# A change to a kernel

A Trainium2 kernel in Tile for eight cores. Each change is traced through the code before it is run; then its result is given, and at the end why.

## The inputs

From the reference program:

~~~python
kernel_name = 'mk_seq_preln_d1_jaxref_r8_a76617'
~~~

The reference program's inputs, by name, type and shape, before any split over the cores:

~~~text
L0_attn_x: bfloat16 [8, 512, 128]
L0_attn_Wq: bfloat16 [128, 128]
L0_attn_bq: bfloat16 [128]
L0_attn_Wk: bfloat16 [128, 128]
L0_attn_bk: bfloat16 [128]
L0_attn_Wv: bfloat16 [128, 128]
L0_attn_bv: bfloat16 [128]
L0_attn_Wo: bfloat16 [128, 128]
L0_attn_bo: bfloat16 [128]
L0_attn_head_mask: bfloat16 [16]
L0_ffn_Wfc_s: bfloat16 [128, 512]
L0_ffn_bfc_s: bfloat16 [512]
L0_ffn_Wproj_s: bfloat16 [512, 128]
L0_ffn_bproj_s: bfloat16 [128]
L0_ffn_Wr: bfloat16 [128, 8]
L0_ffn_Wfc: bfloat16 [8, 128, 512]
L0_ffn_bfc: bfloat16 [8, 512]
L0_ffn_Wproj: bfloat16 [8, 512, 128]
L0_ffn_bproj: bfloat16 [8, 128]
~~~

## The kernel

This version passes the check below.

~~~python
import concourse.bass as bass
import concourse.tile as tile
from concourse import mybir
import numpy as np
import ml_dtypes
from concourse.masks import make_identity
_N_CORES = 8
F32 = mybir.dt.float32
BF16 = mybir.dt.bfloat16
I32 = mybir.dt.int32
U32 = mybir.dt.uint32
ALU = mybir.AluOpType
ACT = mybir.ActivationFunctionType
PSUM = bass.MemoryType.PSUM
H, D, C = 16, 8, 128
T = 512
NT = 4
E = 8
NE = E + 1
HID = 512
EPS = 1e-5
SCALE = 1.0 / (8.0 ** 0.5)
SHIFT = 64.0 / SCALE
(O_ID, O_INDK, O_INDQ, O_BLK, O_PERM, O_GM, O_KM, O_QC, O_KC) = (
    0, 128, 256, 768, 896, 1024, 1028, 1032, 1033)
N_CONST = 1034
def _constants():
    p = np.arange(128)
    a = np.zeros((128, N_CONST), np.float32)
    a[p, O_ID + p] = 1.0
    h, d = p // 8, p % 8
    g, j = h // 4, h % 4
    a[p, O_INDK + 32 * j + g] = 1.0
    a[p, O_INDQ + 128 * g + 32 * j + 8] = -0.5
    r = p % 32
    a[p[r < 4], O_BLK + (p - r + 8)[r < 4]] = 1.0
    a[p, O_PERM + 32 * j + d] = 1.0
    for k in range(4):
        a[g == k, O_GM + k] = 1.0
        a[r == k, O_KM + k] = -0.5
    a[r == 8, O_QC] = SHIFT
    a[r == 8, O_KC] = 1.0
    return a.astype(ml_dtypes.bfloat16)
def input_shard_spec():
    return {"L0_attn_x": (("core_a", "core_b", "hbm"), None, None)}
def kernel(tc, ins, outs):
    nc = tc.nc
    out = outs[0][:, :, :]
    ins = {k: v[tuple(slice(None) for _ in v.shape)] for k, v in ins.items()}
    x = ins["L0_attn_x"]
    Wfc, Wproj = ins["L0_ffn_Wfc"], ins["L0_ffn_Wproj"]
    consts_t = nc.inline_tensor(_constants(), name="consts_t")
    consts = consts_t[:, :]
    with (
        tc.tile_pool(name="const", bufs=1) as cst,
        tc.tile_pool(name="work", bufs=1) as wk,
        tc.tile_pool(name="ptile", bufs=6) as pp,
        tc.tile_pool(name="htile", bufs=4) as hp,
        tc.tile_pool(name="small", bufs=2) as sm,
        tc.tile_pool(name="psS", bufs=3, space=PSUM) as psS,
        tc.tile_pool(name="psA", bufs=2, space=PSUM) as psA,
    ):
        x_sb = cst.tile([128, NT, C], BF16, name="x_sb")
        nc.sync.dma_start(out=x_sb[:], in_=x[0].rearrange("(p n) c -> p n c", n=NT))
        cb = cst.tile([128, N_CONST], BF16, name="cb")
        nc.scalar.dma_start(out=cb[:], in_=consts)
        wnat = cst.tile([128, 4, C], BF16, name="wnat")
        for i, nm in enumerate(("Wq", "Wk", "Wv", "Wo")):
            eng = nc.scalar if i < 2 else nc.sync
            eng.dma_start(out=wnat[:, i, :], in_=ins["L0_attn_" + nm][:, :])
        bqk = cst.tile([128, 2], BF16, name="bqk")
        nc.gpsimd.dma_start(out=bqk[:, 0:1], in_=ins["L0_attn_bq"].rearrange("(p o) -> p o", o=1))
        nc.gpsimd.dma_start(out=bqk[:, 1:2], in_=ins["L0_attn_bk"].rearrange("(p o) -> p o", o=1))
        bv_b = cst.tile([128, C], BF16, name="bv_b")
        nc.sync.dma_start(out=bv_b[:], in_=ins["L0_attn_bv"].partition_broadcast(128))
        bo_b = cst.tile([128, C], BF16, name="bo_b")
        nc.sync.dma_start(out=bo_b[:], in_=ins["L0_attn_bo"].partition_broadcast(128))
        hm = cst.tile([128, H], BF16, name="hm")
        nc.sync.dma_start(out=hm[:], in_=ins["L0_attn_head_mask"].partition_broadcast(128))
        wfc = cst.tile([128, NE, HID], BF16, name="wfc")
        w0b = cst.tile([128, NE, HID], BF16, name="w0b")
        wpj = cst.tile([128, NE, 4, C], BF16, name="wpj")
        wr = cst.tile([128, E], BF16, name="wr")
        wr0 = cst.tile([128, E], BF16, name="wr0")
        bpj = cst.tile([NE, C], BF16, name="bpj")
        nc.sync.dma_start(out=wfc[:, 0, :], in_=ins["L0_ffn_Wfc_s"][:, :])
        nc.sync.dma_start(out=wfc[:, 1:NE, :], in_=Wfc.rearrange("e c h -> c e h"))
        nc.sync.dma_start(out=w0b[:, 0, :], in_=ins["L0_ffn_Wfc_s"][0, :].partition_broadcast(128))
        nc.sync.dma_start(out=w0b[:, 1:NE, :], in_=Wfc[:, 0, :].partition_broadcast(128))
        nc.sync.dma_start(out=wr[:], in_=ins["L0_ffn_Wr"][:, :])
        nc.sync.dma_start(out=wr0[:], in_=ins["L0_ffn_Wr"][0, :].partition_broadcast(128))
        nc.sync.dma_start(out=bpj[0:E, :], in_=ins["L0_ffn_bproj"][:, :])
        nc.sync.dma_start(out=bpj[E:NE, :], in_=ins["L0_ffn_bproj_s"].rearrange("(o c) -> o c", o=1))
        nc.sync.dma_start(
            out=wpj[:, 0, :, :], in_=ins["L0_ffn_Wproj_s"].rearrange("(p j) c -> p j c", j=4)
        )
        nc.sync.dma_start(
            out=wpj[:, 1:NE, :, :], in_=Wproj.rearrange("e (p j) c -> p e j c", j=4)
        )
        ident = cb[:, O_ID : O_ID + 128]
        pidx = cst.tile([128, 1], I32, name="pidx")
        nc.gpsimd.iota(pidx[:], [[0, 1]], base=0, channel_multiplier=1)
        eio = cst.tile([128, E], F32, name="eio")
        nc.gpsimd.iota(eio[:], [[1, E]], base=0, channel_multiplier=0, allow_small_or_imprecise_dtypes=True)
        v_aug = cst.tile([128, NT, H, 10], BF16, name="v_aug")
        nc.gpsimd.memset(v_aug[:, :, :, 8:10], 1.0)
        cfq = cst.tile([128, 2], F32, name="cfq")
        nc.vector.tensor_copy(cfq[:], cb[:, O_QC : O_QC + 2])
        wpad = cst.tile([128, 2, H, 32], BF16, name="wpad")
        nc.gpsimd.memset(wpad[:], 0.0)
        bqkf = cst.tile([128, 2], F32, name="bqkf")
        nc.vector.tensor_copy(bqkf[:], bqk[:])
        bmask = cst.tile([128, 2, 4], BF16, name="bmask")
        for i in range(2):
            nc.vector.tensor_scalar(
                bmask[:, i, :], cb[:, O_GM : O_GM + 4], bqkf[:, i : i + 1], None, ALU.mult
            )
        wT = cst.tile([128, 4, C], BF16, name="wT")
        pw = psA.tile([128, 4, C], BF16, name="pw", tag="aux")
        for i in range(4):
            nc.tensor.transpose(pw[:, i, :], wnat[:, i, :], ident)
        nc.vector.tensor_copy(wT[:], pw[:])
        nc.vector.tensor_copy(
            wpad[:, :, :, 0:8], wT[:, 0:2, :].rearrange("c w (h d) -> c w h d", d=D)
        )
        xh = wk.tile([128, NT, C], BF16, name="xh")
        st = sm.tile([128, NT, 6], F32, name="st")
        mv = sm.tile([128, NT, 2], F32, name="mv")
        for n in range(NT):
            nc.vector.bn_stats(st[:, n, :], x_sb[:, n, :])
            nc.vector.bn_aggr(mv[:, n, :], st[:, n, :])
        epsc = cst.tile([128, 1], F32, name="epsc")
        nc.vector.memset(epsc[:], EPS)
        lnv = sm.tile([128, NT], F32, name="lnv")
        rstd = sm.tile([128, NT], F32, name="rstd")
        nc.scalar.activation(lnv[:], mv[:, :, 1], ACT.Ln, bias=epsc[:], scale=1.0)
        nc.scalar.activation(rstd[:], lnv[:], ACT.Exp, scale=-0.5)
        for n in range(NT):
            nc.vector.tensor_scalar(
                xh[:, n, :], x_sb[:, n, :], mv[:, n, 0:1], rstd[:, n : n + 1], ALU.subtract, ALU.mult
            )
        px = psA.tile([128, NT, C], BF16, name="px", tag="aux")
        for n in range(NT):
            nc.tensor.transpose(px[:, n, :], xh[:, n, :], ident)
        xT = wk.tile([128, T], BF16, name="xT")
        nc.vector.tensor_copy(xT[:], px[:].rearrange("p n c -> p (n c)"))
        qk = psS.tile([128, 2, T], F32, name="qk", tag="S")
        nc.tensor.matmul(qk[:, 1, :], lhsT=wT[:, 1, :], rhs=xT[:], start=True, stop=True)
        nc.tensor.matmul(qk[:, 0, :], lhsT=wT[:, 0, :], rhs=xT[:], start=True, stop=True)
        sq = wk.tile([128, 2, T], BF16, name="sq")
        nc.scalar.activation(sq[:, 1, :], qk[:, 1, :], ACT.Square, bias=bqkf[:, 1:2], scale=1.0)
        nc.scalar.activation(sq[:, 0, :], qk[:, 0, :], ACT.Square, bias=bqkf[:, 0:1], scale=1.0)
        kn = psS.tile([128, T], F32, name="kn", tag="S")
        nc.tensor.matmul(kn[:], lhsT=cb[:, O_INDK : O_INDK + 128], rhs=sq[:, 1, :], start=True, stop=True)
        pb0 = psA.tile([128, 2, 4], F32, name="pb0", tag="aux")
        perm = cb[:, O_PERM : O_PERM + 128]
        nc.tensor.matmul(pb0[:], lhsT=perm, rhs=bmask[:], start=True, stop=True)
        bias0 = wk.tile([128, 2, 4], F32, name="bias0")
        nc.vector.tensor_scalar(bias0[:, 0, :], pb0[:, 0, :], cfq[:, 0:1], None, ALU.add)
        nc.vector.tensor_scalar(bias0[:, 1, :], pb0[:, 1, :], cfq[:, 1:2], None, ALU.add)
        km = sm.tile([128, 1], F32, name="km")
        nc.vector.tensor_reduce(km[:], kn[:], mybir.AxisListType.X, ALU.max)
        kmm = sm.tile([128, 4], BF16, name="kmm")
        nc.vector.tensor_scalar(kmm[:], cb[:, O_KM : O_KM + 4], km[:], None, ALU.mult)
        pb1 = psA.tile([128, 4], F32, name="pb1", tag="aux")
        nc.tensor.matmul(pb1[:], lhsT=cb[:, O_BLK : O_BLK + 128], rhs=kmm[:], start=True, stop=True)
        biasq = wk.tile([128, 4], F32, name="biasq")
        nc.vector.tensor_tensor(biasq[:], pb1[:], bias0[:, 0, :], ALU.add)
        qT = wk.tile([128, 4, T], BF16, name="qT")
        kT = wk.tile([128, 4, T], BF16, name="kT")
        def qkgroup(g):
            pool, tag = (psS, "S") if g == 0 else (psA, "aux")
            pk = pool.tile([128, T], F32, name="pk", tag=tag)
            lw = wpad[:, 1, 4 * g : 4 * g + 4, :].rearrange("c h d -> c (h d)")
            nc.tensor.matmul(pk[:], lhsT=lw, rhs=xT[:], start=True, stop=True)
            if g == 0:
                nc.scalar.activation(kT[:, g, :], pk[:], ACT.Identity, bias=bias0[:, 1, g : g + 1], scale=1.0)
            else:
                nc.vector.tensor_scalar(kT[:, g, :], pk[:], bias0[:, 1, g : g + 1], None, ALU.add)
            pq = pool.tile([128, T], F32, name="pq", tag=tag)
            lw = wpad[:, 0, 4 * g : 4 * g + 4, :].rearrange("c h d -> c (h d)")
            nc.tensor.matmul(pq[:], lhsT=lw, rhs=xT[:], start=True, stop=False)
            nc.tensor.matmul(
                pq[:], lhsT=cb[:, O_INDQ + 128 * g : O_INDQ + 128 * (g + 1)], rhs=sq[:, 0, :],
                start=False, stop=True,
            )
            nc.vector.tensor_scalar(qT[:, g, :], pq[:], biasq[:, g : g + 1], None, ALU.add)
        qkgroup(0)
        pv = psS.tile([128, NT, C], F32, name="pv", tag="S")
        for n in range(NT):
            nc.tensor.matmul(
                pv[:, n, :], lhsT=xT[:, n * 128 : (n + 1) * 128], rhs=wT[:, 2, :], start=True, stop=True
            )
        for n in range(NT):
            nc.vector.tensor_tensor(
                v_aug[:, n, :, 0:8],
                pv[:, n, :].rearrange("p (h d) -> p h d", d=D),
                bv_b[:].rearrange("p (h d) -> p h d", d=D),
                ALU.add,
            )
        for g in range(1, 4):
            qkgroup(g)
        xb = wk.tile([128, NT, C], F32, name="xb")
        for n in range(NT):
            nc.gpsimd.tensor_tensor(xb[:, n, :], x_sb[:, n, :], bo_b[:], ALU.add)
        nc.vector.tensor_tensor(wfc[:], wfc[:], w0b[:], ALU.subtract)
        nc.vector.tensor_tensor(wr[:], wr[:], wr0[:], ALU.subtract)
        nc.sync.dma_start(out=wfc[0:1, 0, :], in_=ins["L0_ffn_bfc_s"].rearrange("(o h) -> o h", o=1))
        nc.sync.dma_start(out=wfc[0:1, 1:NE, :], in_=ins["L0_ffn_bfc"].rearrange("(o e) h -> o e h", o=1))
        mine = [wk.tile([128, 2, C], BF16, name=f"mine{hf}") for hf in range(2)]
        every = [wk.tile([128, 8, 2 * C], BF16, name=f"every{hf}") for hf in range(2)]
        state = [dict() for _ in range(2)]
        def attention(hf):
            q0 = hf * 256
            o = psA.tile([128, 2, H, 9], F32, name=f"o{hf}", tag="aux")
            first = True
            for m in range(4):
                for jp in range(2):
                    for kp in range(2):
                        s = psS.tile([128, 4, 256], F32, name="s", tag="S")
                        for b in range(2):
                            j = 2 * jp + b
                            for k2 in range(2):
                                kt = 2 * kp + k2
                                nc.tensor.matmul(
                                    s[:, 2 * b + k2, :],
                                    lhsT=kT[32 * j : 32 * j + 32, m, kt * 128 : (kt + 1) * 128],
                                    rhs=qT[32 * j : 32 * j + 32, m, q0 : q0 + 256],
                                    start=True,
                                    stop=True,
                                )
                        p = pp.tile([128, 4, 256], BF16, name="p", tag="p")
                        nc.scalar.activation(p[:], s[:], ACT.Exp, scale=SCALE)
                        for b in range(2):
                            h = 4 * m + 2 * jp + b
                            for k2 in range(2):
                                kt = 2 * kp + k2
                                for qt in range(2):
                                    last = m == 3 and jp == 1 and kp == 1 and b == 1 and k2 == 1 and qt == 1
                                    nc.tensor.matmul(
                                        o[:, qt, h, :],
                                        lhsT=p[:, 2 * b + k2, qt * 128 : (qt + 1) * 128],
                                        rhs=v_aug[:, kt, h, 0:9],
                                        start=first,
                                        stop=last,
                                        skip_group_check=True,
                                    )
                                    first = False
            state[hf]["o"] = o
        def post(hf):
            o = state[hf]["o"]
            rz = sm.tile([128, 2, H], F32, name="rz")
            nc.vector.reciprocal(rz[:], o[:, :, :, 8])
            on = sm.tile([128, 2, H, D], BF16, name="on")
            for qt in range(2):
                nc.vector.tensor_tensor(
                    on[:, qt],
                    o[:, qt, :, 0:8],
                    rz[:, qt, :].unsqueeze(2).to_broadcast([128, H, D]),
                    ALU.mult,
                )
            po = psA.tile([128, 2, C], BF16, name="po", tag="aux")
            for qt in range(2):
                nc.tensor.transpose(po[:, qt, :], on[:, qt].rearrange("p h d -> p (h d)"), ident)
            oT = sm.tile([128, 2, C], BF16, name="oT")
            nc.vector.tensor_copy(oT[:], po[:])
            pa = psA.tile([128, 2, C], F32, name="pa", tag="aux")
            for qt in range(2):
                nc.tensor.matmul(pa[:, qt, :], lhsT=oT[:, qt, :], rhs=woT[:], start=True, stop=True)
            acc = wk.tile([128, 2, C], F32, name=f"acc{hf}")
            nc.vector.tensor_tensor(acc[:], pa[:], xb[:, 2 * hf : 2 * hf + 2, :], ALU.add)
            st2 = sm.tile([128, 2, 6], F32, name="st2")
            mv2 = sm.tile([128, 2, 2], F32, name="mv2")
            for qt in range(2):
                nc.vector.bn_stats(st2[:, qt, :], acc[:, qt, :])
                nc.vector.bn_aggr(mv2[:, qt, :], st2[:, qt, :])
            ve = sm.tile([128, 2], F32, name="ve")
            nc.vector.tensor_scalar(ve[:], mv2[:, :, 1], EPS, None, ALU.add)
            vh = sm.tile([128, 2], F32, name="vh")
            nc.vector.tensor_scalar(vh[:], ve[:], -0.5, None, ALU.mult)
            y = sm.tile([128, 2], F32, name="y")
            nc.vector.tensor_scalar(
                y[:].bitcast(I32), ve[:].bitcast(I32), -0.5, float(0x5F3759DF), ALU.mult, ALU.add
            )
            t = sm.tile([128, 2], F32, name="t")
            for _ in range(3):
                nc.vector.tensor_tensor(t[:], y[:], y[:], ALU.mult)
                nc.vector.tensor_tensor(t[:], t[:], vh[:], ALU.mult)
                nc.vector.scalar_tensor_tensor(y[:], t[:], 1.5, y[:], ALU.add, ALU.mult)
            x2 = sm.tile([128, 2, C], BF16, name="x2")
            for qt in range(2):
                nc.vector.tensor_scalar(
                    x2[:, qt, :], acc[:, qt, :], mv2[:, qt, 0:1], y[:, qt : qt + 1], ALU.subtract, ALU.mult
                )
            nc.vector.memset(x2[:, :, 0:1], 1.0)
            p2 = psA.tile([128, 2, C], BF16, name="p2", tag="aux")
            for qt in range(2):
                nc.tensor.transpose(p2[:, qt, :], x2[:, qt, :], ident)
            x2T = wk.tile([128, 256], BF16, name=f"x2T{hf}")
            nc.vector.tensor_copy(x2T[:], p2[:].rearrange("p a c -> p (a c)"))
            state[hf].update(acc=acc, x2T=x2T)
        def router(hf):
            x2T = state[hf]["x2T"]
            pl = psA.tile([128, 2, E], F32, name="pl", tag="aux")
            for qt in range(2):
                nc.tensor.matmul(
                    pl[:, qt, :], lhsT=x2T[:, qt * 128 : (qt + 1) * 128], rhs=wr[:], start=True, stop=True
                )
            lg = sm.tile([128, 2, E], F32, name="lg")
            nc.vector.tensor_copy(lg[:], pl[:])
            mx = sm.tile([128, 2, 8], F32, name="mx")
            ix = sm.tile([128, 2, 8], U32, name="ix")
            for qt in range(2):
                nc.vector.max(mx[:, qt, :], lg[:, qt, :])
                nc.vector.max_index(ix[:, qt, :], mx[:, qt, :], lg[:, qt, :])
            ixf = sm.tile([128, 2, 2], F32, name="ixf")
            nc.vector.tensor_copy(ixf[:], ix[:, :, 0:2])
            df = sm.tile([128, 2], F32, name="df")
            nc.vector.tensor_tensor(df[:], mx[:, :, 0], mx[:, :, 1], ALU.subtract)
            th = sm.tile([128, 2], F32, name="th")
            nc.scalar.activation(th[:], df[:], ACT.Tanh, scale=0.5)
            w12 = sm.tile([128, 2, 2], F32, name="w12")
            nc.vector.tensor_scalar(w12[:, 0, :], th[:], 0.5, 0.5, ALU.mult, ALU.add)
            nc.vector.tensor_scalar(w12[:, 1, :], th[:], -0.5, 0.5, ALU.mult, ALU.add)
            ga = sm.tile([128, 2, E], F32, name="ga")
            gb = sm.tile([128, 2, E], F32, name="gb")
            for qt in range(2):
                nc.vector.tensor_scalar(
                    ga[:, qt, :], eio[:], ixf[:, qt, 0:1], w12[:, 0, qt : qt + 1], ALU.is_equal, ALU.mult
                )
                nc.vector.tensor_scalar(
                    gb[:, qt, :], eio[:], ixf[:, qt, 1:2], w12[:, 1, qt : qt + 1], ALU.is_equal, ALU.mult
                )
            gate = wk.tile([128, 2, E], F32, name=f"gate{hf}")
            nc.vector.tensor_tensor(gate[:], ga[:], gb[:], ALU.add)
            gbf = sm.tile([128, 2, NE], BF16, name="gbf")
            nc.vector.memset(gbf[:], 1.0)
            nc.vector.tensor_copy(gbf[:, :, 0:E], gate[:])
            pg = psA.tile([NE, 2, C], BF16, name="pg", tag="aux")
            for qt in range(2):
                nc.tensor.transpose(pg[:, qt, :], gbf[:, qt, :], ident)
            gT = wk.tile([NE, 2, C], BF16, name=f"gT{hf}")
            nc.vector.tensor_copy(gT[:], pg[:])
            state[hf].update(gate=gate, gT=gT)
        def fc(hf, e):
            x2T = state[hf]["x2T"]
            f = psS.tile([128, 4, 256], F32, name="f", tag="S")
            wv = wfc[:, e, :].rearrange("c (p j) -> c j p", j=4)
            for j in range(4):
                nc.tensor.matmul(f[:, j, :], lhsT=wv[:, j, :], rhs=x2T[:], start=True, stop=True)
            h = hp.tile([128, 4, 256], BF16, name="h", tag="h")
            nc.scalar.activation(h[:], f[:], ACT.Gelu_apprx_tanh)
            return h
        def proj(hf, e, h):
            pr = psA.tile([128, 2, C], F32, name="pr", tag="aux")
            for qt in range(2):
                for j in range(4):
                    nc.tensor.matmul(
                        pr[:, qt, :],
                        lhsT=h[:, j, qt * 128 : (qt + 1) * 128],
                        rhs=wpj[:, e, j, :],
                        start=(j == 0),
                        stop=(j == 3),
                    )
            acc, gate = state[hf]["acc"], state[hf].get("gate")
            if e == 0:
                nc.vector.tensor_tensor(acc[:], pr[:], acc[:], ALU.add)
            else:
                dst = mine[hf] if e == NE - 1 else acc
                for qt in range(2):
                    nc.vector.scalar_tensor_tensor(
                        dst[:, qt, :], pr[:, qt, :], gate[:, qt, e - 1 : e], acc[:, qt, :], ALU.mult, ALU.add
                    )
        def bias(hf):
            pb = psA.tile([128, 2, C], F32, name="pb", tag="aux")
            gT = state[hf]["gT"]
            for qt in range(2):
                nc.tensor.matmul(pb[:, qt, :], lhsT=gT[:, qt, :], rhs=bpj[:], start=True, stop=True)
            acc = state[hf]["acc"]
            nc.vector.tensor_tensor(acc[:], pb[:], acc[:], ALU.add)
        def moe(hf):
            for e in range(NE):
                h = fc(hf, e)
                if e == 0:
                    router(hf)
                proj(hf, e, h)
                if e == 1:
                    bias(hf)
        hmx = cst.tile([128, 1], F32, name="hmx")
        hsel = cst.tile([128, H], F32, name="hsel")
        hio = cst.tile([128, H], F32, name="hio")
        nc.gpsimd.iota(hio[:], [[1, H]], base=0, channel_multiplier=0, allow_small_or_imprecise_dtypes=True)
        ph = cst.tile([128, 1], I32, name="ph")
        nc.vector.tensor_scalar(ph[:], pidx[:], 3, None, ALU.logical_shift_right)
        phf = cst.tile([128, 1], F32, name="phf")
        nc.vector.tensor_copy(phf[:], ph[:])
        nc.vector.scalar_tensor_tensor(
            hsel[:], hio[:], phf[:], hm[:], ALU.is_equal, ALU.mult, accum_out=hmx[:]
        )
        woT = cst.tile([128, C], BF16, name="woT")
        nc.vector.tensor_scalar(woT[:], wT[:, 3, :], hmx[:], None, ALU.mult)
        attention(0)
        attention(1)
        post(0)
        post(1)
        moe(0)
        moe(1)
        with tc.collective(
            replica_groups=[list(range(8))], shared_outs=[e[:] for e in every], sems=2
        ) as cc:
            for hf in range(2):
                cc.remote_dma_broadcast_einops(
                    every[hf][:],
                    mine[hf][:].rearrange("p n c -> p (n c)"),
                    remote_sem=cc.sems[hf],
                    repeat="R p f -> S p R f",
                )
            for hf in range(2):
                cc.wait_inc(cc.sems[hf], 16, acquire=[every[hf][:]])
        ov = out.rearrange("r (p a n) c -> a p r (n c)", a=2, n=2)
        for hf in range(2):
            nc.sync.dma_start(out=ov[hf], in_=every[hf][:])
~~~

## The check

Each version is built for the chip and then run in the instruction-level simulator with its race detector on. The run must end, and the outputs must be finite and agree with the reference within bounds. A version can fail by a data race, a semaphore race, a deadlock, NaN or inf, wrong values, a read of memory that it has not written, or a refusal by the build. The simulator fills memory that was never written with NaN and refuses most reads of bytes that still belong to an earlier tile. Tile gives a tile its slot at its first write; tiles of one tag take their slots in the order in which the code first writes them, while other ready work may be reordered; a deadlock over slots is found when the kernel is built.

## Change 1, to the kernel above

~~~diff
--- before.py
+++ after.py
@@ -20,26 +20,26 @@
 HID = 512
 EPS = 1e-5
 SCALE = 1.0 / (8.0 ** 0.5)
-SHIFT = 64.0 / SCALE
-(O_ID, O_INDK, O_INDQ, O_BLK, O_PERM, O_GM, O_KM, O_QC, O_KC) = (
-    0, 128, 256, 768, 896, 1024, 1028, 1032, 1033)
-N_CONST = 1034
+SHIFT = 72.0 / SCALE
+(O_INDK, O_INDQ, O_PERM, O_GM, O_BC, O_SEL, O_HS, O_EIO) = (0, 512, 1024, 1152, 1156, 1164, 1168, 1184)
+N_CONST = 1192
 def _constants():
     p = np.arange(128)
     a = np.zeros((128, N_CONST), np.float32)
-    a[p, O_ID + p] = 1.0
     h, d = p // 8, p % 8
     g, j = h // 4, h % 4
-    a[p, O_INDK + 32 * j + g] = 1.0
-    a[p, O_INDQ + 128 * g + 32 * j + 8] = -0.5
     r = p % 32
-    a[p[r < 4], O_BLK + (p - r + 8)[r < 4]] = 1.0
+    a[p, O_INDK + 128 * g + 32 * j + 8] = -0.5
+    a[p, O_INDQ + 128 * g + 32 * j + 9] = -0.5
     a[p, O_PERM + 32 * j + d] = 1.0
     for k in range(4):
         a[g == k, O_GM + k] = 1.0
-        a[r == k, O_KM + k] = -0.5
-    a[r == 8, O_QC] = SHIFT
-    a[r == 8, O_KC] = 1.0
+        a[p == 32 * k + 8, O_SEL + k] = -1.0
+    a[r == 8, O_BC : O_BC + 4] = 1.0
+    a[r == 9, O_BC : O_BC + 4] = SHIFT
+    a[r == 9, O_BC + 4 : O_BC + 8] = 1.0
+    a[p, O_HS + h] = 1.0
+    a[:, O_EIO : O_EIO + 8] = np.arange(8)
     return a.astype(ml_dtypes.bfloat16)
 def input_shard_spec():
     return {"L0_attn_x": (("core_a", "core_b", "hbm"), None, None)}
@@ -54,25 +54,33 @@
     with (
         tc.tile_pool(name="const", bufs=1) as cst,
         tc.tile_pool(name="work", bufs=1) as wk,
-        tc.tile_pool(name="ptile", bufs=6) as pp,
+        tc.tile_pool(name="ptile", bufs=8) as pp,
         tc.tile_pool(name="htile", bufs=4) as hp,
         tc.tile_pool(name="small", bufs=2) as sm,
         tc.tile_pool(name="psS", bufs=3, space=PSUM) as psS,
         tc.tile_pool(name="psA", bufs=2, space=PSUM) as psA,
     ):
+        zero = cst.tile([128, T], BF16, name="zero")
+        nc.vector.memset(zero[:], 0.0)
+        mhalf = cst.tile([128, NT], F32, name="mhalf")
+        nc.vector.memset(mhalf[:], -0.5)
+        identt = cst.tile([128, 128], BF16, name="ident")
+        make_identity(nc, identt[:])
+        ident = identt[:]
         x_sb = cst.tile([128, NT, C], BF16, name="x_sb")
         nc.sync.dma_start(out=x_sb[:], in_=x[0].rearrange("(p n) c -> p n c", n=NT))
+        wnat = cst.tile([128, 4, C], BF16, name="wnat")
+        nc.scalar.dma_start(out=wnat[:, 1, :], in_=ins["L0_attn_Wk"][:, :])
+        nc.sync.dma_start(out=wnat[:, 0, :], in_=ins["L0_attn_Wq"][:, :])
         cb = cst.tile([128, N_CONST], BF16, name="cb")
+        bqk = cst.tile([128, 2], BF16, name="bqk")
+        nc.scalar.dma_start(out=bqk[:, 1:2], in_=ins["L0_attn_bk"].rearrange("(p o) -> p o", o=1))
+        nc.sync.dma_start(out=bqk[:, 0:1], in_=ins["L0_attn_bq"].rearrange("(p o) -> p o", o=1))
         nc.scalar.dma_start(out=cb[:], in_=consts)
-        wnat = cst.tile([128, 4, C], BF16, name="wnat")
-        for i, nm in enumerate(("Wq", "Wk", "Wv", "Wo")):
-            eng = nc.scalar if i < 2 else nc.sync
-            eng.dma_start(out=wnat[:, i, :], in_=ins["L0_attn_" + nm][:, :])
-        bqk = cst.tile([128, 2], BF16, name="bqk")
-        nc.gpsimd.dma_start(out=bqk[:, 0:1], in_=ins["L0_attn_bq"].rearrange("(p o) -> p o", o=1))
-        nc.gpsimd.dma_start(out=bqk[:, 1:2], in_=ins["L0_attn_bk"].rearrange("(p o) -> p o", o=1))
+        nc.sync.dma_start(out=wnat[:, 2, :], in_=ins["L0_attn_Wv"][:, :])
         bv_b = cst.tile([128, C], BF16, name="bv_b")
         nc.sync.dma_start(out=bv_b[:], in_=ins["L0_attn_bv"].partition_broadcast(128))
+        nc.sync.dma_start(out=wnat[:, 3, :], in_=ins["L0_attn_Wo"][:, :])
         bo_b = cst.tile([128, C], BF16, name="bo_b")
         nc.sync.dma_start(out=bo_b[:], in_=ins["L0_attn_bo"].partition_broadcast(128))
         hm = cst.tile([128, H], BF16, name="hm")
@@ -83,170 +91,215 @@
         wr = cst.tile([128, E], BF16, name="wr")
         wr0 = cst.tile([128, E], BF16, name="wr0")
         bpj = cst.tile([NE, C], BF16, name="bpj")
+        nc.sync.dma_start(out=wr[:], in_=ins["L0_ffn_Wr"][:, :])
+        nc.sync.dma_start(out=wr0[:], in_=ins["L0_ffn_Wr"][0, :].partition_broadcast(128))
+        nc.sync.dma_start(out=bpj[0:E, :], in_=ins["L0_ffn_bproj"][:, :])
+        nc.sync.dma_start(out=bpj[E:NE, :], in_=ins["L0_ffn_bproj_s"].rearrange("(o c) -> o c", o=1))
         nc.sync.dma_start(out=wfc[:, 0, :], in_=ins["L0_ffn_Wfc_s"][:, :])
         nc.sync.dma_start(out=wfc[:, 1:NE, :], in_=Wfc.rearrange("e c h -> c e h"))
         nc.sync.dma_start(out=w0b[:, 0, :], in_=ins["L0_ffn_Wfc_s"][0, :].partition_broadcast(128))
         nc.sync.dma_start(out=w0b[:, 1:NE, :], in_=Wfc[:, 0, :].partition_broadcast(128))
-        nc.sync.dma_start(out=wr[:], in_=ins["L0_ffn_Wr"][:, :])
-        nc.sync.dma_start(out=wr0[:], in_=ins["L0_ffn_Wr"][0, :].partition_broadcast(128))
-        nc.sync.dma_start(out=bpj[0:E, :], in_=ins["L0_ffn_bproj"][:, :])
-        nc.sync.dma_start(out=bpj[E:NE, :], in_=ins["L0_ffn_bproj_s"].rearrange("(o c) -> o c", o=1))
         nc.sync.dma_start(
             out=wpj[:, 0, :, :], in_=ins["L0_ffn_Wproj_s"].rearrange("(p j) c -> p j c", j=4)
         )
         nc.sync.dma_start(
             out=wpj[:, 1:NE, :, :], in_=Wproj.rearrange("e (p j) c -> p e j c", j=4)
         )
-        ident = cb[:, O_ID : O_ID + 128]
-        pidx = cst.tile([128, 1], I32, name="pidx")
-        nc.gpsimd.iota(pidx[:], [[0, 1]], base=0, channel_multiplier=1)
-        eio = cst.tile([128, E], F32, name="eio")
-        nc.gpsimd.iota(eio[:], [[1, E]], base=0, channel_multiplier=0, allow_small_or_imprecise_dtypes=True)
-        v_aug = cst.tile([128, NT, H, 10], BF16, name="v_aug")
-        nc.gpsimd.memset(v_aug[:, :, :, 8:10], 1.0)
-        cfq = cst.tile([128, 2], F32, name="cfq")
-        nc.vector.tensor_copy(cfq[:], cb[:, O_QC : O_QC + 2])
         wpad = cst.tile([128, 2, H, 32], BF16, name="wpad")
-        nc.gpsimd.memset(wpad[:], 0.0)
+        nc.gpsimd.memset(wpad[:, 1], 0.0)
+        nc.gpsimd.memset(wpad[:, 0], 0.0)
+        ones = cst.tile([128, 128], BF16, name="ones")
+        nc.gpsimd.memset(ones[:], 1.0)
+        warm = psS.tile([128, 2, T], F32, name="warm", tag="S")
+        for i in range(8):
+            nc.tensor.matmul(warm[:, 0, :], lhsT=zero[:, 0:128], rhs=zero[:], start=True, stop=True)
+        xh = wk.tile([128, NT, C], BF16, name="xh")
+        xT = wk.tile([128, T], BF16, name="xT")
+        wT = cst.tile([128, 4, C], BF16, name="wT")
         bqkf = cst.tile([128, 2], F32, name="bqkf")
-        nc.vector.tensor_copy(bqkf[:], bqk[:])
         bmask = cst.tile([128, 2, 4], BF16, name="bmask")
+        bias0 = wk.tile([128, 2, 4], F32, name="bias0")
+        def layernorm(dst, src, n, tagn):
+            st = sm.tile([128, n, 6], F32, name="st" + tagn)
+            mv = sm.tile([128, n, 2], F32, name="mv" + tagn)
+            for i in range(n):
+                nc.vector.bn_stats(st[:, i, :], src[:, i, :])
+                nc.vector.bn_aggr(mv[:, i, :], st[:, i, :])
+            rstd = sm.tile([128, n], F32, name="rstd" + tagn)
+            nc.gpsimd.tensor_scalar(rstd[:], mv[:, :, 1], EPS, None, ALU.add)
+            nc.gpsimd.tensor_tensor(rstd[:], rstd[:], mhalf[:, 0:n], ALU.pow)
+            for i in range(n):
+                nc.vector.tensor_scalar(
+                    dst[:, i, :], src[:, i, :], mv[:, i, 0:1], rstd[:, i : i + 1], ALU.subtract, ALU.mult
+                )
+        def wtrans(idx):
+            pw = psA.tile([128, len(idx), C], BF16, name="pw", tag="aux")
+            for k, i in enumerate(idx):
+                nc.tensor.transpose(pw[:, k, :], wnat[:, i, :], ident)
+            return pw
+        def xtrans(hf):
+            px = psA.tile([128, 2, C], BF16, name="px", tag="aux")
+            for k in range(2):
+                nc.tensor.transpose(px[:, k, :], xh[:, 2 * hf + k, :], ident)
+            nc.vector.tensor_copy(xT[:, 256 * hf : 256 * hf + 256], px[:].rearrange("p n c -> p (n c)"))
+        layernorm(xh[:, 0:2, :], x_sb[:, 0:2, :], 2, "a")
+        pw = wtrans((0, 1))
+        nc.scalar.activation(wT[:, 0:2, :], pw[:], ACT.Copy)
+        nc.scalar.activation(wpad[:, 1, :, 0:8], pw[:, 1, :].rearrange("c (h d) -> c h d", d=D), ACT.Copy)
+        nc.scalar.activation(wpad[:, 0, :, 0:8], pw[:, 0, :].rearrange("c (h d) -> c h d", d=D), ACT.Copy)
+        nc.gpsimd.tensor_copy(bqkf[:], bqk[:])
+        xtrans(0)
+        layernorm(xh[:, 2:4, :], x_sb[:, 2:4, :], 2, "b")
         for i in range(2):
-            nc.vector.tensor_scalar(
+            nc.gpsimd.tensor_scalar(
                 bmask[:, i, :], cb[:, O_GM : O_GM + 4], bqkf[:, i : i + 1], None, ALU.mult
             )
-        wT = cst.tile([128, 4, C], BF16, name="wT")
-        pw = psA.tile([128, 4, C], BF16, name="pw", tag="aux")
-        for i in range(4):
-            nc.tensor.transpose(pw[:, i, :], wnat[:, i, :], ident)
-        nc.vector.tensor_copy(wT[:], pw[:])
-        nc.vector.tensor_copy(
-            wpad[:, :, :, 0:8], wT[:, 0:2, :].rearrange("c w (h d) -> c w h d", d=D)
+        pb0 = psA.tile([128, 8], F32, name="pb0", tag="aux")
+        nc.tensor.matmul(
+            pb0[:], lhsT=cb[:, O_PERM : O_PERM + 128], rhs=bmask[:].rearrange("p a b -> p (a b)"),
+            start=True, stop=True,
         )
-        xh = wk.tile([128, NT, C], BF16, name="xh")
-        st = sm.tile([128, NT, 6], F32, name="st")
-        mv = sm.tile([128, NT, 2], F32, name="mv")
-        for n in range(NT):
-            nc.vector.bn_stats(st[:, n, :], x_sb[:, n, :])
-            nc.vector.bn_aggr(mv[:, n, :], st[:, n, :])
-        epsc = cst.tile([128, 1], F32, name="epsc")
-        nc.vector.memset(epsc[:], EPS)
-        lnv = sm.tile([128, NT], F32, name="lnv")
-        rstd = sm.tile([128, NT], F32, name="rstd")
-        nc.scalar.activation(lnv[:], mv[:, :, 1], ACT.Ln, bias=epsc[:], scale=1.0)
-        nc.scalar.activation(rstd[:], lnv[:], ACT.Exp, scale=-0.5)
-        for n in range(NT):
-            nc.vector.tensor_scalar(
-                xh[:, n, :], x_sb[:, n, :], mv[:, n, 0:1], rstd[:, n : n + 1], ALU.subtract, ALU.mult
-            )
-        px = psA.tile([128, NT, C], BF16, name="px", tag="aux")
-        for n in range(NT):
-            nc.tensor.transpose(px[:, n, :], xh[:, n, :], ident)
-        xT = wk.tile([128, T], BF16, name="xT")
-        nc.vector.tensor_copy(xT[:], px[:].rearrange("p n c -> p (n c)"))
-        qk = psS.tile([128, 2, T], F32, name="qk", tag="S")
-        nc.tensor.matmul(qk[:, 1, :], lhsT=wT[:, 1, :], rhs=xT[:], start=True, stop=True)
-        nc.tensor.matmul(qk[:, 0, :], lhsT=wT[:, 0, :], rhs=xT[:], start=True, stop=True)
-        sq = wk.tile([128, 2, T], BF16, name="sq")
-        nc.scalar.activation(sq[:, 1, :], qk[:, 1, :], ACT.Square, bias=bqkf[:, 1:2], scale=1.0)
-        nc.scalar.activation(sq[:, 0, :], qk[:, 0, :], ACT.Square, bias=bqkf[:, 0:1], scale=1.0)
-        kn = psS.tile([128, T], F32, name="kn", tag="S")
-        nc.tensor.matmul(kn[:], lhsT=cb[:, O_INDK : O_INDK + 128], rhs=sq[:, 1, :], start=True, stop=True)
-        pb0 = psA.tile([128, 2, 4], F32, name="pb0", tag="aux")
-        perm = cb[:, O_PERM : O_PERM + 128]
-        nc.tensor.matmul(pb0[:], lhsT=perm, rhs=bmask[:], start=True, stop=True)
-        bias0 = wk.tile([128, 2, 4], F32, name="bias0")
-        nc.vector.tensor_scalar(bias0[:, 0, :], pb0[:, 0, :], cfq[:, 0:1], None, ALU.add)
-        nc.vector.tensor_scalar(bias0[:, 1, :], pb0[:, 1, :], cfq[:, 1:2], None, ALU.add)
-        km = sm.tile([128, 1], F32, name="km")
-        nc.vector.tensor_reduce(km[:], kn[:], mybir.AxisListType.X, ALU.max)
-        kmm = sm.tile([128, 4], BF16, name="kmm")
-        nc.vector.tensor_scalar(kmm[:], cb[:, O_KM : O_KM + 4], km[:], None, ALU.mult)
-        pb1 = psA.tile([128, 4], F32, name="pb1", tag="aux")
-        nc.tensor.matmul(pb1[:], lhsT=cb[:, O_BLK : O_BLK + 128], rhs=kmm[:], start=True, stop=True)
-        biasq = wk.tile([128, 4], F32, name="biasq")
-        nc.vector.tensor_tensor(biasq[:], pb1[:], bias0[:, 0, :], ALU.add)
+        nc.vector.tensor_tensor(
+            bias0[:].rearrange("p a b -> p (a b)"), pb0[:], cb[:, O_BC : O_BC + 8], ALU.add
+        )
         qT = wk.tile([128, 4, T], BF16, name="qT")
         kT = wk.tile([128, 4, T], BF16, name="kT")
+        sq = wk.tile([128, 2, T], BF16, name="sq")
+        qk = psS.tile([128, 2, T], F32, name="qk", tag="S")
+        pkq0 = psS.tile([128, 2, T], F32, name="pkq0", tag="S")
+        def proj_in(dst, w, hf, first, last):
+            cols = slice(256 * hf, 256 * hf + 256)
+            nc.tensor.matmul(dst[:, w, cols], lhsT=wT[:, w, :], rhs=xT[:, cols], start=first, stop=last,
+                             skip_group_check=True)
+        def padded(dst, w, g, cols, first):
+            lw = wpad[:, w, 4 * g : 4 * g + 4, :].rearrange("c h d -> c (h d)")
+            nc.tensor.matmul(dst, lhsT=lw, rhs=xT[:, cols], start=first, stop=False, skip_group_check=True)
+        def aug(dst, w, g, cols, last):
+            o_ = (O_INDQ, O_INDK)[w] + 128 * g
+            nc.tensor.matmul(dst, lhsT=cb[:, o_ : o_ + 128], rhs=sq[:, w, cols], start=False, stop=last,
+                             skip_group_check=True)
+        def evac(w, g, cols, src, eng):
+            dst = (qT, kT)[w][:, g, cols]
+            b = bias0[:, w, g : g + 1]
+            if eng is nc.scalar:
+                nc.scalar.activation(dst, src, ACT.Identity, bias=b, scale=1.0)
+            else:
+                eng.tensor_scalar(dst, src, b, None, ALU.add)
+        for hf in range(2):
+            cols = slice(256 * hf, 256 * hf + 256)
+            if hf == 1:
+                xtrans(1)
+            for w in (1, 0):
+                proj_in(qk, w, hf, hf == 0, hf == 1)
+                nc.scalar.activation(
+                    sq[:, w, cols], qk[:, w, cols], ACT.Square, bias=bqkf[:, w : w + 1], scale=1.0
+                )
+            for w in (1, 0):
+                padded(pkq0[:, w, cols], w, 0, cols, hf == 0)
+            for w in (1, 0):
+                aug(pkq0[:, w, cols], w, 0, cols, hf == 1)
+                evac(w, 0, cols, pkq0[:, w, cols], nc.vector)
+        full = slice(0, T)
         def qkgroup(g):
-            pool, tag = (psS, "S") if g == 0 else (psA, "aux")
-            pk = pool.tile([128, T], F32, name="pk", tag=tag)
-            lw = wpad[:, 1, 4 * g : 4 * g + 4, :].rearrange("c h d -> c (h d)")
-            nc.tensor.matmul(pk[:], lhsT=lw, rhs=xT[:], start=True, stop=True)
-            if g == 0:
-                nc.scalar.activation(kT[:, g, :], pk[:], ACT.Identity, bias=bias0[:, 1, g : g + 1], scale=1.0)
-            else:
-                nc.vector.tensor_scalar(kT[:, g, :], pk[:], bias0[:, 1, g : g + 1], None, ALU.add)
-            pq = pool.tile([128, T], F32, name="pq", tag=tag)
-            lw = wpad[:, 0, 4 * g : 4 * g + 4, :].rearrange("c h d -> c (h d)")
-            nc.tensor.matmul(pq[:], lhsT=lw, rhs=xT[:], start=True, stop=False)
-            nc.tensor.matmul(
-                pq[:], lhsT=cb[:, O_INDQ + 128 * g : O_INDQ + 128 * (g + 1)], rhs=sq[:, 0, :],
-                start=False, stop=True,
+            for w in (1, 0):
+                pk = psA.tile([128, T], F32, name="pk", tag="aux")
+                padded(pk[:], w, g, full, True)
+                aug(pk[:], w, g, full, True)
+                evac(w, g, full, pk[:], nc.vector)
+        v_aug = cst.tile([128, NT, H, 10], BF16, name="v_aug")
+        v_sb = wk.tile([128, NT, C], BF16, name="v_sb")
+        kmin = wk.tile([128, 4], F32, name="kmin")
+        kms = wk.tile([128, 4, 4], BF16, name="kms")
+        wkey = wk.tile([128, 4, NT, 4], F32, name="wkey")
+        sel = cb[:, O_SEL : O_SEL + 4]
+        def values():
+            pw2 = wtrans((2, 3))
+            nc.vector.tensor_copy(wT[:, 2:4, :], pw2[:])
+            pv = psA.tile([128, NT, C], F32, name="pv", tag="aux")
+            for n in range(NT):
+                nc.tensor.matmul(
+                    pv[:, n, :], lhsT=xT[:, n * 128 : (n + 1) * 128], rhs=wT[:, 2, :], start=True, stop=True
+                )
+            nc.vector.tensor_tensor(
+                v_sb[:], pv[:], bv_b[:].unsqueeze(1).to_broadcast([128, NT, C]), ALU.add
             )
-            nc.vector.tensor_scalar(qT[:, g, :], pq[:], biasq[:, g : g + 1], None, ALU.add)
-        qkgroup(0)
-        pv = psS.tile([128, NT, C], F32, name="pv", tag="S")
-        for n in range(NT):
-            nc.tensor.matmul(
-                pv[:, n, :], lhsT=xT[:, n * 128 : (n + 1) * 128], rhs=wT[:, 2, :], start=True, stop=True
-            )
-        for n in range(NT):
-            nc.vector.tensor_tensor(
-                v_aug[:, n, :, 0:8],
-                pv[:, n, :].rearrange("p (h d) -> p h d", d=D),
-                bv_b[:].rearrange("p (h d) -> p h d", d=D),
-                ALU.add,
-            )
-        for g in range(1, 4):
-            qkgroup(g)
+        def weights(gs):
+            n = len(gs)
+            pkw = psA.tile([128, n, NT, 4], F32, name="pkw", tag="aux")
+            for i, g in enumerate(gs):
+                nc.vector.tensor_reduce(kmin[:, g : g + 1], kT[:, g, :], mybir.AxisListType.X, ALU.min)
+                nc.vector.tensor_scalar(kms[:, g, :], sel, kmin[:, g : g + 1], -1.0, ALU.mult, ALU.mult)
+                nc.tensor.matmul(
+                    pkw[:, i], lhsT=ones[:], rhs=kms[:, g, :].unsqueeze(1).to_broadcast([128, NT, 4]),
+                    start=(i == 0), stop=False, skip_group_check=True,
+                )
+                for kt in range(NT):
+                    nc.tensor.matmul(
+                        pkw[:, i, kt, :], lhsT=kT[:, g, kt * 128 : (kt + 1) * 128], rhs=sel,
+                        start=False, stop=(i == n - 1 and kt == NT - 1), skip_group_check=True,
+                    )
+            g0 = gs[0]
+            nc.scalar.activation(wkey[:, g0 : g0 + n], pkw[:], ACT.Exp, scale=SCALE)
+            for g in gs:
+                nc.vector.tensor_tensor(
+                    v_aug[:, :, 4 * g : 4 * g + 4, 0:8],
+                    v_sb[:, :, 32 * g : 32 * g + 32].rearrange("p n (h d) -> p n h d", d=D),
+                    wkey[:, g].unsqueeze(3).to_broadcast([128, NT, 4, D]),
+                    ALU.mult,
+                )
+                nc.vector.tensor_copy(v_aug[:, :, 4 * g : 4 * g + 4, 8], wkey[:, g])
         xb = wk.tile([128, NT, C], F32, name="xb")
         for n in range(NT):
             nc.gpsimd.tensor_tensor(xb[:, n, :], x_sb[:, n, :], bo_b[:], ALU.add)
-        nc.vector.tensor_tensor(wfc[:], wfc[:], w0b[:], ALU.subtract)
-        nc.vector.tensor_tensor(wr[:], wr[:], wr0[:], ALU.subtract)
-        nc.sync.dma_start(out=wfc[0:1, 0, :], in_=ins["L0_ffn_bfc_s"].rearrange("(o h) -> o h", o=1))
-        nc.sync.dma_start(out=wfc[0:1, 1:NE, :], in_=ins["L0_ffn_bfc"].rearrange("(o e) h -> o e h", o=1))
+        def fold():
+            nc.vector.tensor_tensor(wr[:], wr[:], wr0[:], ALU.subtract)
+            for e in range(NE):
+                nc.vector.tensor_tensor(wfc[:, e, :], wfc[:, e, :], w0b[:, e, :], ALU.subtract)
+            nc.sync.dma_start(out=wfc[0:1, 0, :], in_=ins["L0_ffn_bfc_s"].rearrange("(o h) -> o h", o=1))
+            nc.sync.dma_start(
+                out=wfc[0:1, 1:NE, :], in_=ins["L0_ffn_bfc"].rearrange("(o e) h -> o e h", o=1)
+            )
         mine = [wk.tile([128, 2, C], BF16, name=f"mine{hf}") for hf in range(2)]
         every = [wk.tile([128, 8, 2 * C], BF16, name=f"every{hf}") for hf in range(2)]
         state = [dict() for _ in range(2)]
-        def attention(hf):
+        def sexp(hf, m, jp, kp):
             q0 = hf * 256
-            o = psA.tile([128, 2, H, 9], F32, name=f"o{hf}", tag="aux")
-            first = True
-            for m in range(4):
+            s = psS.tile([128, 4, 256], F32, name="s", tag="S")
+            for k2 in range(2):
+                for b in range(2):
+                    j = 2 * jp + b
+                    kt = 2 * kp + k2
+                    nc.tensor.matmul(
+                        s[:, 2 * b + k2, :],
+                        lhsT=kT[32 * j : 32 * j + 32, m, kt * 128 : (kt + 1) * 128],
+                        rhs=qT[32 * j : 32 * j + 32, m, q0 : q0 + 256],
+                        start=True,
+                        stop=True,
+                    )
+            p = pp.tile([128, 4, 256], BF16, name="p", tag="p")
+            nc.scalar.activation(p[:], s[:], ACT.Exp, scale=SCALE)
+            return p
+        def pvmul(hf, m, jp, kp, p):
+            if "o" not in state[hf]:
+                state[hf]["o"] = psA.tile([128, 2, H, 9], F32, name=f"o{hf}", tag="aux")
+            o = state[hf]["o"]
+            for b in range(2):
+                h = 4 * m + 2 * jp + b
+                for k2 in range(2):
+                    for qt in range(2):
+                        nc.tensor.matmul(
+                            o[:, qt, h, :],
+                            lhsT=p[:, 2 * b + k2, qt * 128 : (qt + 1) * 128],
+                            rhs=v_aug[:, 2 * kp + k2, h, 0:9],
+                            start=m == 0 and jp == 0 and kp == 0 and b == 0 and k2 == 0 and qt == 0,
+                            stop=m == 3 and jp == 1 and kp == 1 and b == 1 and k2 == 1 and qt == 1,
+                            skip_group_check=True,
+                        )
+        def attention(hf, m0, m1):
+            for m in range(m0, m1):
                 for jp in range(2):
                     for kp in range(2):
-                        s = psS.tile([128, 4, 256], F32, name="s", tag="S")
-                        for b in range(2):
-                            j = 2 * jp + b
-                            for k2 in range(2):
-                                kt = 2 * kp + k2
-                                nc.tensor.matmul(
-                                    s[:, 2 * b + k2, :],
-                                    lhsT=kT[32 * j : 32 * j + 32, m, kt * 128 : (kt + 1) * 128],
-                                    rhs=qT[32 * j : 32 * j + 32, m, q0 : q0 + 256],
-                                    start=True,
-                                    stop=True,
-                                )
-                        p = pp.tile([128, 4, 256], BF16, name="p", tag="p")
-                        nc.scalar.activation(p[:], s[:], ACT.Exp, scale=SCALE)
-                        for b in range(2):
-                            h = 4 * m + 2 * jp + b
-                            for k2 in range(2):
-                                kt = 2 * kp + k2
-                                for qt in range(2):
-                                    last = m == 3 and jp == 1 and kp == 1 and b == 1 and k2 == 1 and qt == 1
-                                    nc.tensor.matmul(
-                                        o[:, qt, h, :],
-                                        lhsT=p[:, 2 * b + k2, qt * 128 : (qt + 1) * 128],
-                                        rhs=v_aug[:, kt, h, 0:9],
-                                        start=first,
-                                        stop=last,
-                                        skip_group_check=True,
-                                    )
-                                    first = False
-            state[hf]["o"] = o
+                        pvmul(hf, m, jp, kp, sexp(hf, m, jp, kp))
         def post(hf):
             o = state[hf]["o"]
             rz = sm.tile([128, 2, H], F32, name="rz")
@@ -269,29 +322,8 @@
                 nc.tensor.matmul(pa[:, qt, :], lhsT=oT[:, qt, :], rhs=woT[:], start=True, stop=True)
             acc = wk.tile([128, 2, C], F32, name=f"acc{hf}")
             nc.vector.tensor_tensor(acc[:], pa[:], xb[:, 2 * hf : 2 * hf + 2, :], ALU.add)
-            st2 = sm.tile([128, 2, 6], F32, name="st2")
-            mv2 = sm.tile([128, 2, 2], F32, name="mv2")
-            for qt in range(2):
-                nc.vector.bn_stats(st2[:, qt, :], acc[:, qt, :])
-                nc.vector.bn_aggr(mv2[:, qt, :], st2[:, qt, :])
-            ve = sm.tile([128, 2], F32, name="ve")
-            nc.vector.tensor_scalar(ve[:], mv2[:, :, 1], EPS, None, ALU.add)
-            vh = sm.tile([128, 2], F32, name="vh")
-            nc.vector.tensor_scalar(vh[:], ve[:], -0.5, None, ALU.mult)
-            y = sm.tile([128, 2], F32, name="y")
-            nc.vector.tensor_scalar(
-                y[:].bitcast(I32), ve[:].bitcast(I32), -0.5, float(0x5F3759DF), ALU.mult, ALU.add
-            )
-            t = sm.tile([128, 2], F32, name="t")
-            for _ in range(3):
-                nc.vector.tensor_tensor(t[:], y[:], y[:], ALU.mult)
-                nc.vector.tensor_tensor(t[:], t[:], vh[:], ALU.mult)
-                nc.vector.scalar_tensor_tensor(y[:], t[:], 1.5, y[:], ALU.add, ALU.mult)
             x2 = sm.tile([128, 2, C], BF16, name="x2")
-            for qt in range(2):
-                nc.vector.tensor_scalar(
-                    x2[:, qt, :], acc[:, qt, :], mv2[:, qt, 0:1], y[:, qt : qt + 1], ALU.subtract, ALU.mult
-                )
+            layernorm(x2, acc, 2, "c")
             nc.vector.memset(x2[:, :, 0:1], 1.0)
             p2 = psA.tile([128, 2, C], BF16, name="p2", tag="aux")
             for qt in range(2):
@@ -326,10 +358,10 @@
             gb = sm.tile([128, 2, E], F32, name="gb")
             for qt in range(2):
                 nc.vector.tensor_scalar(
-                    ga[:, qt, :], eio[:], ixf[:, qt, 0:1], w12[:, 0, qt : qt + 1], ALU.is_equal, ALU.mult
+                    ga[:, qt, :], cb[:, O_EIO : O_EIO + E], ixf[:, qt, 0:1], w12[:, 0, qt : qt + 1], ALU.is_equal, ALU.mult
                 )
                 nc.vector.tensor_scalar(
-                    gb[:, qt, :], eio[:], ixf[:, qt, 1:2], w12[:, 1, qt : qt + 1], ALU.is_equal, ALU.mult
+                    gb[:, qt, :], cb[:, O_EIO : O_EIO + E], ixf[:, qt, 1:2], w12[:, 1, qt : qt + 1], ALU.is_equal, ALU.mult
                 )
             gate = wk.tile([128, 2, E], F32, name=f"gate{hf}")
             nc.vector.tensor_tensor(gate[:], ga[:], gb[:], ALU.add)
@@ -381,28 +413,33 @@
         def moe(hf):
             for e in range(NE):
                 h = fc(hf, e)
-                if e == 0:
-                    router(hf)
                 proj(hf, e, h)
                 if e == 1:
                     bias(hf)
+        woT = cst.tile([128, C], BF16, name="woT")
         hmx = cst.tile([128, 1], F32, name="hmx")
         hsel = cst.tile([128, H], F32, name="hsel")
-        hio = cst.tile([128, H], F32, name="hio")
-        nc.gpsimd.iota(hio[:], [[1, H]], base=0, channel_multiplier=0, allow_small_or_imprecise_dtypes=True)
-        ph = cst.tile([128, 1], I32, name="ph")
-        nc.vector.tensor_scalar(ph[:], pidx[:], 3, None, ALU.logical_shift_right)
-        phf = cst.tile([128, 1], F32, name="phf")
-        nc.vector.tensor_copy(phf[:], ph[:])
+        order = [(jp, kp) for kp in range(2) for jp in range(2)]
+        ps = [sexp(0, 0, jp, kp) for jp, kp in order]
+        values()
+        weights((0,))
+        for (jp, kp), p in zip(order, ps):
+            pvmul(0, 0, jp, kp, p)
+        for g in range(1, 4):
+            qkgroup(g)
+        weights((1, 2, 3))
+        attention(0, 1, 4)
         nc.vector.scalar_tensor_tensor(
-            hsel[:], hio[:], phf[:], hm[:], ALU.is_equal, ALU.mult, accum_out=hmx[:]
+            hsel[:], hm[:], 1.0, cb[:, O_HS : O_HS + H], ALU.mult, ALU.mult, accum_out=hmx[:]
         )
-        woT = cst.tile([128, C], BF16, name="woT")
         nc.vector.tensor_scalar(woT[:], wT[:, 3, :], hmx[:], None, ALU.mult)
-        attention(0)
-        attention(1)
+        fold()
+        attention(1, 0, 1)
         post(0)
+        router(0)
+        attention(1, 1, 4)
         post(1)
+        router(1)
         moe(0)
         moe(1)
         with tc.collective(
~~~

### Trace

1. The diff in order.
 - Constants: the SHIFT value and column layout change, and `N_CONST` becomes 1192.
 - Pools: `ptile` goes from 6 to 8 buffers. New tiles `zero`, `mhalf`, `ident`, `ones`; PSUM tile `warm` on tag S.
 - Loads: DMAs are reordered over the sync and scalar queues.
 - Layernorm: Ln/Exp and the bit trick become gpsimd `ALU.pow`.
 - Projection: `qk` and `pkq0` (tag S) are filled in column halves; groups 1 to 3 use `pk` (aux).
 - Values: `v_aug` is scaled by `wkey`, made in `weights` through `pkw` (aux).
 - Attention: split into `sexp` and `pvmul`; `o0`/`o1` are created lazily on aux.
 - Gate: iotas become `cb` columns.
 - Order: `fold`, `post`, `router` and `attention` are interleaved; the collective is unchanged.

2. Constant ranges. INDK 0..511, INDQ 512..1023, PERM 1024..1151, GM 1152..1155, BC 1156..1163, SEL 1164..1167, HS 1168..1183, EIO 1184..1191. These are disjoint and end at 1192. The slices `O_BC : O_BC + 8`, `O_HS + H` and `O_EIO + E` fit; 0..7 are exact in bf16.

3. Does the algebra still give softmax? For q (w=0), row 8 is 0 + 1 and row 9 is SHIFT - 0.5|q|². For k, row 8 is -0.5|k|² and row 9 is 1. The score is SHIFT + q·k - 0.5|q|² - 0.5|k|². `sel` holds -1 at partition 32k+8, so `kms` is +kmin there. The ones matmul adds kmin to every output row, and the `kT` matmul adds +0.5|k|². So `wkey = exp(SCALE*(kmin - kT8))`, at most 1. The key term in p times wkey is a constant per head, which cancels in `rz`. Both uses read the same bf16 `kT` row, so its rounding cancels too. The peak is about e^72, near 2e31, which fits bf16 and fp32 sums over 512 keys. Only rounding of `v_aug` and its column 8 is added.

4. Who writes `v_aug`? `weights` writes columns 0:8 by the multiply and column 8 by `tensor_copy`, for heads 4g..4g+3 and all four key tiles. `pvmul` reads `0:9`. Column 9 is never written and never read. Group 0 is written before the first pvmul, groups 1..3 before `attention(0, 1, 4)`.

5. Accumulation bits in `pkq0`. w=0 and w=1 lie in separate 2 KiB banks. At hf=0 `padded` starts on columns 0:256, and the Trainium skill's PSUM page says such a start clears the bits of the whole bank. `aug` adds there. At hf=1 `padded` has start=False on 256:512, where bits are clear, so it overwrites, then `aug` adds. Does evac at hf=0 read an open group? It does, after `aug` with stop=False; that same page permits a synchronised mid-group read, `skip_group_check=True` is set, and Tile orders engines within a bank. `qk` follows the same pattern with one matmul per half.

6. Bits in `pkw`. Start occurs only at i=0 on `pkw[:, 0]`. At i=1 and i=2 the ones matmul writes other columns with clear bits and overwrites; the kt matmuls then add. For n=3 the tile holds 48 fp32 values, inside one bank. Could i=1 run before i=0's start? The calls are traced in order on one engine into the same bank, where queue order applies. `o` relies on one start in the same manner, with its start still the first pvmul: m, jp, kp, b, k2, qt all 0, and `order` begins with (0,0).

7. Row tiles in `sexp`. Loop order is now k2 outside, b inside, so output indices go 0, 2, 1, 3. Each index is 1 KiB: b=0 stays in bank 0, b=1 in bank 1. Row group j=2jp+b therefore never shares a bank with another j inside one tile. Slot reuse passes through the Exp read.

8. Are three S slots and two aux slots enough?
 - S: `warm`, `qk`, `pkq0` take three slots of 4 KiB, six banks; two aux banks make eight. `warm` has no reader and is released after its eight matmuls. The first s takes the slot of `warm`; later ones need `qk` read by Square, `pkq0` by evac, or an earlier s by Exp, all earlier work. Four p tiles are held in `ps` out of eight.
 - aux: before `o0`, `pw`, `px`, `pb0`, `px`, `pw2`, `pv`, `pkw` pass through two slots, each released by a copy, add or Exp not needing a later aux tile. `o0` then pins one slot. The six `pk` tiles and the second `pkw` use the other in turn. `o1` takes that slot. `po` waits for `o0`, whose readers `rz` and `on` need only attention 0. `pa`, `p2`, `pl`, `pg` reuse it while `o1` is live. `post(1)` then finds a slot freed by `pg`. No cycle appears.

9. Operand legality.
 - Gpsimd operands are `mv`, `rstd`, `mhalf`, `bqk`, `cb`, `bmask`, all SBUF. Tensor-tensor `ALU.pow` on two fp32 tiles computes (var+EPS)^-0.5, with `mhalf` set to -0.5 first; the Trainium skill does not say whether that op is accepted there, which remains a residual risk.
 - The `v_aug` multiply needs three free dimensions (4, 4, 8), which fits a 3-D pattern.
 - Matmuls take bf16 operands; the zero-step `kms` view is a moving operand with 16 columns, matching `pkw[:, i]`.
 - PSUM narrow writes arise only from transposes, with 128 contiguous bf16 per output.

10. First reads after moved writers. `wnat` 0 and 1 are loaded before `wtrans((0, 1))`, 2 and 3 before `values`. `wT` is filled in two halves; `woT` reads index 3 after `values`. `wpad` is zeroed by gpsimd, then ACT copies 0:8, an ordered overlap. `bias0` covers all 8 columns. `ident` comes from `make_identity`, already imported. `woT` and `hmx` are written before `post(0)`.

11. `fold` and routing. Per-expert subtraction covers all nine slices, then the row 0 DMAs follow; Tile orders write after write, and `fc` comes later. `wr` is folded before `router(0)`. Each router sets gate and gT before its `moe`. `accum_out` keeps op1 mult, with the mask now in `cb`; only the single matching head contributes, so its sum is the same.

12. Weighing. No step produced a fault. The riskiest new access is the unflagged hf=1 write into `pkq0`, closed by the bank-wide clear of `padded(..., hf == 0)`. Remaining doubt lies in gpsimd pow and the extra bf16 rounding. The forecast is a pass.

Verdict before the run: it passes the check (chance of passing: 80 in 100).

### Result

The version passed the check.

## Why change 1 passed

A near version read memory that it had not written, or went out of bounds:

~~~text
concourse.bass_interp.WorkerFailure: Worker process crashed during simulation: 1 (exit code 1), 2 (exit code 1), 3 (exit code 1), 4 (exit code 1), 5 (exit code 1), 6 (exit code 1), 7 (exit code 1), 8 (exit code 1)
Worker 1 raised RuntimeError: Attempt to read data for sbuf tensor v_aug_245 (id: 39) accessed memory that's uninitialized
(The other workers' errors are in this exception's `raised`, and on stderr.)
~~~

From that version to this one (the hunks that bear on the fault; one other is left out):

~~~diff
--- before.py
+++ after.py
@@ -263,42 +263,42 @@
         every = [wk.tile([128, 8, 2 * C], BF16, name=f"every{hf}") for hf in range(2)]
         state = [dict() for _ in range(2)]
-        def attention(hf, m0, m1):
+        def sexp(hf, m, jp, kp):
             q0 = hf * 256
-            if m0 == 0:
+            s = psS.tile([128, 4, 256], F32, name="s", tag="S")
+            for k2 in range(2):
+                for b in range(2):
+                    j = 2 * jp + b
+                    kt = 2 * kp + k2
+                    nc.tensor.matmul(
+                        s[:, 2 * b + k2, :],
+                        lhsT=kT[32 * j : 32 * j + 32, m, kt * 128 : (kt + 1) * 128],
+                        rhs=qT[32 * j : 32 * j + 32, m, q0 : q0 + 256],
+                        start=True,
+                        stop=True,
+                    )
+            p = pp.tile([128, 4, 256], BF16, name="p", tag="p")
+            nc.scalar.activation(p[:], s[:], ACT.Exp, scale=SCALE)
+            return p
+        def pvmul(hf, m, jp, kp, p):
+            if "o" not in state[hf]:
                 state[hf]["o"] = psA.tile([128, 2, H, 9], F32, name=f"o{hf}", tag="aux")
             o = state[hf]["o"]
-            first = m0 == 0
+            for b in range(2):
+                h = 4 * m + 2 * jp + b
+                for k2 in range(2):
+                    for qt in range(2):
+                        nc.tensor.matmul(
+                            o[:, qt, h, :],
+                            lhsT=p[:, 2 * b + k2, qt * 128 : (qt + 1) * 128],
+                            rhs=v_aug[:, 2 * kp + k2, h, 0:9],
+                            start=m == 0 and jp == 0 and kp == 0 and b == 0 and k2 == 0 and qt == 0,
+                            stop=m == 3 and jp == 1 and kp == 1 and b == 1 and k2 == 1 and qt == 1,
+                            skip_group_check=True,
+                        )
+        def attention(hf, m0, m1):
             for m in range(m0, m1):
                 for jp in range(2):
                     for kp in range(2):
-                        s = psS.tile([128, 4, 256], F32, name="s", tag="S")
-                        for b in range(2):
-                            j = 2 * jp + b
-                            for k2 in range(2):
-                                kt = 2 * kp + k2
-                                nc.tensor.matmul(
-                                    s[:, 2 * b + k2, :],
-                                    lhsT=kT[32 * j : 32 * j + 32, m, kt * 128 : (kt + 1) * 128],
-                                    rhs=qT[32 * j : 32 * j + 32, m, q0 : q0 + 256],
-                                    start=True,
-                                    stop=True,
-                                )
-                        p = pp.tile([128, 4, 256], BF16, name="p", tag="p")
-                        nc.scalar.activation(p[:], s[:], ACT.Exp, scale=SCALE)
-                        for b in range(2):
-                            h = 4 * m + 2 * jp + b
-                            for k2 in range(2):
-                                kt = 2 * kp + k2
-                                for qt in range(2):
-                                    last = m == 3 and jp == 1 and kp == 1 and b == 1 and k2 == 1 and qt == 1
-                                    nc.tensor.matmul(
-                                        o[:, qt, h, :],
-                                        lhsT=p[:, 2 * b + k2, qt * 128 : (qt + 1) * 128],
-                                        rhs=v_aug[:, kt, h, 0:9],
-                                        start=first,
-                                        stop=last,
-                                        skip_group_check=True,
-                                    )
-                                    first = False
+                        pvmul(hf, m, jp, kp, sexp(hf, m, jp, kp))
         def post(hf):
             o = state[hf]["o"]
@@ -420,7 +420,10 @@
         hmx = cst.tile([128, 1], F32, name="hmx")
         hsel = cst.tile([128, H], F32, name="hsel")
-        attention(0, 0, 1)
+        order = [(jp, kp) for kp in range(2) for jp in range(2)]
+        ps = [sexp(0, 0, jp, kp) for jp, kp in order]
         values()
         weights((0,))
+        for (jp, kp), p in zip(order, ps):
+            pvmul(0, 0, jp, kp, p)
         for g in range(1, 4):
             qkgroup(g)
~~~

The place most easily broken is the order between the group-0 value products and the code that fills `v_aug`. The product reads `rhs=v_aug[:, 2 * kp + k2, h, 0:9]`. The change removed the old `nc.gpsimd.memset(v_aug[:, :, :, 8:10], 1.0)`, so every byte read now comes from `weights`: the `wkey` multiply writes columns 0:8 and `nc.vector.tensor_copy(v_aug[:, :, 4 * g : 4 * g + 4, 8], wkey[:, g])` writes column 8.

The scores need only `kT` and `qT`, so `ps = [sexp(0, 0, jp, kp) for jp, kp in order]` may precede them. `values()` and `weights((0,))` follow, and only then the `pvmul(0, 0, jp, kp, p)` loop. Heads 4 to 15 are filled by `weights((1, 2, 3))` before `attention(0, 1, 4)`.

The near version called `attention(0, 0, 1)` ahead of `values()`; that call held scores and value products together. Tile derives dependencies from the traced order, so a read traced before its writer gets no edge to wait on. The message names the tensor, `v_aug_245`, as uninitialized. Splitting the function into `sexp` and `pvmul`, and moving the second after `weights((0,))`, removes that read. The deciding rule, that a read must follow its writer in the traced code, comes from the code and the message.

On a chip. No chip run of this version is shown, and a pass in the simulator leaves that open.

The trace in hindsight. Step 4 decided it: it names both writers of `v_aug` and places group 0's ahead of the first `pvmul`, which is exactly where the near version failed.

Step 9 is false as a full list: "Gpsimd operands are `mv`, `rstd`, `mhalf`, `bqk`, `cb`, `bmask`" leaves out, among others, `bqkf`, `wpad` and `ones`, which gpsimd also writes in the changed code. Those left out are SBUF tiles too, so its conclusion holds.

The other counts recheck: six `pk` tiles, 48 values in the larger `pkw`, eight PSUM banks, score order 0, 2, 1, 3.

The pass settles step 9's doubt that the build and simulator accept gpsimd `ALU.pow`, and step 12's that the added bf16 rounding stays within bounds. No step rests on left-out lines.

To carry over. When a change moves work ahead of the code that fills an operand, split the part that does not read the operand from the part that does, and check that each reading call is traced after the writers that fill the bytes it reads, especially where an early memset was removed.
